# A change to a kernel

A Trainium2 kernel in raw Bass. Each change is traced through the code before it is run; then its result is given, and at the end why.

## The inputs

From the reference program:

~~~python
kernel_name = 'mk_hybrid_d1_jaxref_r4_43a904'
~~~

The reference program's inputs, by name, type and shape:

~~~text
L0_attn_a_x: float32 [2, 1024, 512]
L0_attn_a_W_qkv: float32 [1536, 512]
L0_attn_a_b_qkv: float32 [1536]
L0_attn_a_W_out: float32 [512, 512]
L0_attn_a_b_out: float32 [512]
L0_attn_b_w_qkv: float32 [512, 1536]
L0_attn_b_b_qkv: float32 [1536]
L0_attn_b_w_proj: float32 [512, 512]
L0_attn_b_b_proj: float32 [512]
L0_ffn_w_gate: float32 [2048, 512]
L0_ffn_w_up: float32 [2048, 512]
L0_ffn_w_down: float32 [512, 2048]
~~~

## The kernel

This version passes the check below. Parts that the changes do not touch are left out, as marked.

~~~python
from contextlib import ExitStack
import concourse.bass as bass
from concourse import mybir
F32 = mybir.dt.float32
F32R = mybir.dt.float32r
BF16 = mybir.dt.bfloat16
ALU = mybir.AluOpType
ACT = mybir.ActivationFunctionType
P = 128
BATCH, TOKENS, DIM, HIDDEN, HEADS = 2, 1024, 512, 2048, 16
LAYERS = 2
HEAD = DIM // HEADS
SCALE = float(HEAD) ** -0.5
EPS = 1e-5
KT = DIM // P
TT = TOKENS // P
CHUNK = 512
CT = CHUNK // P
CHUNKS = TOKENS // CHUNK
GH = P // HEAD
GROUPS = HEADS // GH
UNITS = GROUPS * CHUNKS
BLOCK = 256
BT = BLOCK // P
BLOCKS = HIDDEN // BLOCK
STEPS = BLOCKS * CHUNKS
SLOT = 1024
V_SLOTS, QK_SLOT0, WO_SLOT0, FFN_SLOT0 = (0, 1), 2, 2 + GROUPS, 4 + GROUPS
SLOTS = FFN_SLOT0 + 3 * BLOCKS
RING_SLOTS = 5
SHIFT_AT, SHIFT = WO_SLOT0, (-SLOTS) % RING_SLOTS
def place(i):
    return (i + (SHIFT if i >= SHIFT_AT else 0)) % RING_SLOTS
def slot_before(i):
    return max((j for j in range(i) if place(j) == place(i)), default=None)
def unit(u):
    return u // CHUNKS, u % CHUNKS
def key_tiles(u):
    return CT * (unit(u)[1] + 1)
def downs_after(s):
    return {0: (), STEPS - 2: (s - 1, s), STEPS - 1: (s,)}.get(s, (s - 1,))
def ring_order():
    yield from (("ln1", 0), ("ln1", 1), ("v", 0), ("v", 1), ("proj", 0))
    yield from (("ln1", 2), ("ln1", 3), ("v", 2), ("v", 3))
    for u in range(UNITS):
        if u:
            yield ("proj", u)
        yield from (("s1", u, s) for s in range(GH * CT))
        yield ("mt", u)
    yield from (("ln2", 0), ("ln2", 1))
    for x in range(STEPS):
        yield from (("gu", x, t) for t in range(BT))
        if x == 0:
            yield from (("ln2", 2), ("ln2", 3))
RING = {name: n for n, name in enumerate(ring_order())}
RING_USES = len(RING)
assert RING_USES % 2 == 0 and SLOTS % 2 == 0
J_BASE = [sum(key_tiles(v) for v in range(u)) for u in range(UNITS)]
KEY_STEPS = sum(key_tiles(u) for u in range(UNITS))
S2_STEPS = GH * KEY_STEPS
ROWS = TT + STEPS * CT
HID_TILES = STEPS * BT
STACKED = ((0, 2), (0, 3), (1, 2))
def block_kernel(nc, x_in, attn_w, ffn_w, qk_bias, row_bias, out):
    with ExitStack() as ctx:
        def sb(name, shape, dt=F32):
            return ctx.enter_context(nc.sbuf_tensor(name, shape, dt))
        def sem(name):
            return ctx.enter_context(nc.semaphore(name))
        x = sb("x", [P, TT, DIM])
        xt_hi = sb("xt_hi", [P, KT, TOKENS], F32R)
        xt_lo = sb("xt_lo", [P, KT, TOKENS], F32R)
        v = sb("v", [P, TT, DIM])
        attn = sb("attn", [P, GROUPS, TOKENS])
        kq_stack = sb("kq_stack", [P, 5, GH, CHUNK], F32R)
        k_stack = kq_stack[:, 0:3, :, :]
        q_stack = kq_stack[:, 3:5, :, :]
        h_parts = q_stack.rearrange("p b (s t) n -> p b s t n", s=2)
        prob = sb("prob", [P, 2, GH, CHUNK])
        silu = prob[:, 0, 0:2, :]
        hidden = prob[:, 1, 0:2, :]
        kq_parts = sb("kq_parts", [P, 4, CHUNK], F32R)
        mask_row = sb("mask_row", [P, TOKENS], BF16)
        xn = sb("xn", [P, 2, DIM])
        sum_out = xn[:, :, :].bitcast(BF16)
        w_hi = sb("w_hi", [P, RING_SLOTS, SLOT], F32R)
        w_lo = sb("w_lo", [P, RING_SLOTS, SLOT], F32R)
        w_stage = sb("w_stage", [P, 2, SLOT])
        recip = sb("recip", [P, CHUNK])
        bias_rows = sb("bias_rows", [P, 2, DIM])
        bias_qk = sb("bias_qk", [P, 2, GROUPS])
        ident = sb("ident", [P, P])
        ones = sb("ones", [P, HEAD])
        row_max = sb("row_max", [P, 2, GH * CT])
# ... lines 95 to 101 left out
        ring = [ctx.enter_context(nc.psum_tensor(f"ring{i}", [P, 2, CHUNK], F32)) for i in range(2)]
        bank = [ctx.enter_context(nc.psum_tensor(f"bank{i}", [P, CHUNK], F32)) for i in range(4)]
        out_bank, den_bank = bank[2], bank[3]
# ... lines 105 to 107 left out
        kq_stacked = [[sem(f"kq_stacked{n}_{h}") for h in range(GH)] for n in range(2)]
        max_stacked = [sem("max_stacked0"), sem("max_stacked1")]
        const_ready, w_split, w_hi_done = sem("const_ready"), sem("w_split"), sem("w_hi_done")
        rstd_ready, out_bias_added, mask_done = sem("rstd_ready"), sem("out_bias_added"), sem("mask_done")
        ring_full, s2_full, pv_done, rows_full = sem("ring_full"), sem("s2_full"), sem("pv_done"), sem("rows_full")
        xt_hi_ready, qk_hi_ready, prob_ready, silu_ready = (
            sem("xt_hi_ready"), sem("qk_hi_ready"), sem("prob_ready"), sem("silu_ready"))
        ring_drained, stats_done, var_ready, xn_ready = (
            sem("ring_drained"), sem("stats_done"), sem("var_ready"), sem("xn_ready"))
        max_ready, nm_hi_done, max_split, recip_done = (
            sem("max_ready"), sem("nm_hi_done"), sem("max_split"), sem("recip_done"))
        attn_ready, attn_hi_done, attn_split = sem("attn_ready"), sem("attn_hi_done"), sem("attn_split")
        h_hi_done, h_ready, rows_drained = sem("h_hi_done"), sem("h_ready"), sem("rows_drained")
        RING_CREDIT = 2
        def buffer_of(name):
            return ring[RING[name] % 2]
        def full(it, name):
            return it * RING_USES + RING[name] + 1
        def drained(it, name):
            return it * RING_USES + RING[name] + 1 + RING_CREDIT
        def buffer_free(it, name):
            return it * RING_USES + RING[name] - 1 + RING_CREDIT
        def stacked(it, u, each):
            return 16 * each * (it * (UNITS // 2) + u // 2 + 1)
        CONSTS = 5
        def wait_alone(eng, semaphore, value):
            if not isinstance(value, int):
                value = eng.snap(eng.to_reg(value))
            eng.wait_ge(const_ready, CONSTS)
            eng.wait_ge(semaphore, value)
        block = ctx.enter_context(nc.Block())
        @block.sync
        def _(sp):
            def load_weights(i, it, attn_src):
                if i >= 2 or it is not None:
                    wait_alone(sp, w_split, (0 if it is None else it * SLOTS) + i - 1)
                j = i % SLOTS
                src = attn_src[j] if j < FFN_SLOT0 else ffn_w[j - FFN_SLOT0]
                sp.dma_start(w_stage[:, j % 2, :], src).then_inc(w_loaded[j % 2], 16)
# ... lines 147 to 150 left out
                                 ).then_inc(bias_loaded, 16)
            def stack_qk(it, u):
                wait_alone(sp, ring_drained, drained(it, ("proj", u)))
                kb, qb = u % 3, 3 + u % 2
                for h in range(GH):
                    rows = slice(h * HEAD, (h + 1) * HEAD)
                    for n, (k, q) in enumerate(STACKED):
                        src = kq_parts[rows, k:q + 1:q - k, :].bitcast(F32)
                        dst = kq_stack[n * HEAD:(n + 1) * HEAD, kb:qb + 1:qb - kb, h, :].bitcast(F32)
                        sp.dma_start(dst, src).then_inc(kq_stacked[u % 2][h], 16)
            def stack_max(it, u):
                wait_alone(sp, max_split, it * UNITS + u + 1)
                for r, part in ((3 * HEAD, nm_hi), (3 * HEAD + 1, nm_lo)):
                    row = q_stack[r:r + 1, u % 2, :, :].rearrange("p h (t n) -> p (h t) n", n=P)
                    sp.dma_start(row.bitcast(F32), part[:, :].bitcast(F32)).then_inc(max_stacked[u % 2], 16)
            def tiles(rows, c):
                return rows.rearrange("(t p) d -> p t d", p=P)[:, c * CT:(c + 1) * CT, :]
            def load_x(batch):
# ... lines 169 to 176 left out
            with sp.Fori(0, BATCH) as b:
                with sp.Fori(0, LAYERS) as layer:
# ... lines 179 to 181 left out
                    stack_qk(it, 0)
                    load_weights(5, it, own)
                    load_weights(6, it, own)
                    stack_max(it, 0)
                    load_weights(7, it, own)
                    for u in range(1, UNITS):
                        stack_qk(it, u)
                        stack_max(it, u)
                        if u == UNITS - 2:
                            load_weights(8, it, own)
                    for i in range(9, 12):
                        load_weights(i, it, own)
                    wait_alone(sp, out_bias_added, it * TT + TT)
                    load_biases(1 - layer)
                    for i in range(12, SLOTS + 4):
# ... lines 197 to 209 left out
        def _(pool):
            def split_weights(it, i):
                j = i % SLOTS
                n = it * SLOTS + i
                wait_alone(pool, w_loaded[j % 2], (it * (SLOTS // 2) + i // 2 + 1) * 16)
                before = slot_before(j)
                if before is None and i >= SLOTS:
                    before = max(q for q in range(SLOTS) if place(q) == place(j))
                if before is not None:
                    after = last_product(before)
                    if after[0] == "rows":
                        wait_alone(pool, rows_full, it * ROWS + after[1] + 1)
                    else:
                        wait_alone(pool, ring_full, full(it, after))
                hi, lo, src = w_hi[:, place(j), :], w_lo[:, place(j), :], w_stage[:, j % 2, :]
                pool.tensor_scalar(hi, src, 1.0, 0.0, ALU.mult, ALU.add).then_inc(w_hi_done, 1)
                pool.wait_ge(w_hi_done, n + 1)
                pool.tensor_tensor(lo, src, hi.bitcast(F32), ALU.subtract).then_inc(w_split, 1)
            def last_product(i):
                if i in V_SLOTS:
                    return ("v", TT // 2 - 1)
                if i < WO_SLOT0:
                    return ("proj", (i - QK_SLOT0) * CHUNKS + CHUNKS - 1)
                if i < FFN_SLOT0:
# ... lines 234 to 261 left out
            with pool.Fori(0, BATCH * LAYERS) as it:
# ... lines 263 to 267 left out
                pool.wait_ge(xn_ready, it * 2 * TT + TT)
                pool.wait_ge(bias_loaded, it * 48 + 48)
                for t in range(TT):
                    pool.tensor_tensor(x[:, t, :], x[:, t, :], bias_rows[:, 1, :], ALU.add).then_inc(out_bias_added, 1)
                for u in range(UNITS):
                    mask_probs(it, u)
                    if u == 5:
                        split_weights(it, 6)
                    if u == 6:
                        for i in range(7, 11):
                            split_weights(it, i)
                for c in range(CHUNKS):
                    inverse_deviation(it, 1, c)
                for i in range(11, SLOTS + 2):
                    split_weights(it, i)
        @block.scalar
        def _(act):
            with act.Fori(0, BATCH * LAYERS) as it:
                def xt_to_hi(name):
                    r = name[1]
                    act.wait_ge(ring_full, full(it, name))
                    src = buffer_of(name)[:, :, :].rearrange("p t (k n) -> p k t n", n=P)
                    dst = xt_hi[:, :, 2 * r * P:(2 * r + 2) * P].rearrange("p k (t n) -> p k t n", n=P)
                    act.activation(dst, src, ACT.Copy).then_inc(xt_hi_ready, 1)
                def qk_to_hi(u):
                    g, _ = unit(u)
                    act.wait_ge(ring_full, full(it, ("proj", u)))
                    if u == 0:
                        act.wait_ge(bias_loaded, it * 48 + 48)
                    for w in range(2):
                        act.activation(kq_parts[:, 2 - 2 * w, :], buffer_of(("proj", u))[:, w, :], ACT.Identity,
                                       bias=bias_qk[:, w, g:g + 1]).then_inc(qk_hi_ready, 1)
# ... lines 300 to 312 left out
                qk_to_hi(0)
                xt_to_hi(("ln1", 2))
                xt_to_hi(("ln1", 3))
                for u in range(UNITS):
                    if u + 1 < UNITS:
                        qk_to_hi(u + 1)
                    exps(u)
                xt_to_hi(("ln2", 0))
                xt_to_hi(("ln2", 1))
# ... lines 322 to 331 left out
                        xt_to_hi(("ln2", 3))
        @block.vector
        def _(dve):
            dve.memset(k_stack[3 * HEAD:3 * HEAD + 2, :, :, :].bitcast(F32), 1.0).then_inc(ring_drained, 1)
            dve.memset(ones[:, :], 1.0).then_inc(ring_drained, 1)
            dve.wait_ge(const_ready, CONSTS)
            def iteration(it, b):
# ... lines 339 to 348 left out
                def normalise_pair(ln, r):
                    if r:
                        dve.wait_ge(ring_full, full(it, (f"ln{ln + 1}", r - 1)))
                    dve.wait_ge(rstd_ready, it * 2 * CHUNKS + ln * CHUNKS + 2 * r // CT + 1)
                    for t in (2 * r, 2 * r + 1):
                        dve.tensor_scalar(xn[:, t % 2, :], x[:, t, :], mean_var[:, t, 0:1], rstd[:, t:t + 1],
                                          ALU.subtract, ALU.mult).then_inc(xn_ready, 1)
                def xt_to_lo(ln, r):
                    name = (f"ln{ln + 1}", r)
                    dve.wait_ge(xt_hi_ready, it * TT + ln * (TT // 2) + r + 1)
                    for t in range(2):
                        cols = slice((2 * r + t) * P, (2 * r + t + 1) * P)
                        src = buffer_of(name)[:, t, :].rearrange("p (k n) -> p k n", n=P)
                        ins = dve.tensor_tensor(xt_lo[:, :, cols], src, xt_hi[:, :, cols].bitcast(F32), ALU.subtract)
                    ins.then_inc(ring_drained, 1)
                def take_v(r):
                    dve.wait_ge(ring_full, full(it, ("v", r)))
                    for t in range(2):
                        ins = dve.tensor_tensor(v[:, 2 * r + t, :], buffer_of(("v", r))[:, t, :], bias_rows[:, 0, :],
                                                ALU.add)
                    ins.then_inc(ring_drained, 1)
                def qk_to_lo(u):
                    g, _ = unit(u)
                    for w in range(2):
                        dve.wait_ge(qk_hi_ready, it * 2 * UNITS + 2 * u + w + 1)
                        part = 2 - 2 * w
                        ins = dve.scalar_tensor_tensor(kq_parts[:, part + 1, :], buffer_of(("proj", u))[:, w, :],
                                                       bias_qk[:, w, g:g + 1], kq_parts[:, part, :].bitcast(F32),
                                                       ALU.add, ALU.subtract)
                    ins.then_inc(ring_drained, 1)
                def maxima(u):
                    _, c = unit(u)
                    for s in range(GH * CT):
                        keys = (c * CT + s % CT + 1) * P
                        src = buffer_of(("s1", u, s))[:, :, :].rearrange("p b n -> p (b n)")
                        wait_alone(dve, ring_full, full(it, ("s1", u, s)))
                        ins = dve.tensor_tensor_reduce(
                            out=sum_out[:, s % 2, 0:keys], in0=src[:, 0:keys], in1=mask_row[:, TOKENS - keys:],
                            scale=1.0, scalar=-3.3e38, op0=ALU.add, op1=ALU.max,
                            accum_out=row_max[:, u % 2, s:s + 1])
                        ins.then_inc(ring_drained, 1)
                    dve.wait_ge(ring_full, full(it, ("mt", u)))
                    src = buffer_of(("mt", u))[0:GH * CT, 0, 0:P]
                    if u:
                        dve.wait_ge(max_stacked[(u - 1) % 2], stacked(it, u - 1, 2))
                    dve.tensor_scalar(nm_hi[:, :], src, -1.0, None, ALU.mult).then_inc(nm_hi_done, 1)
                    dve.wait_ge(nm_hi_done, it * UNITS + u + 1)
                    dve.scalar_tensor_tensor(nm_lo[:, :], src, -1.0, nm_hi[:, :].bitcast(F32), ALU.mult,
                                             ALU.subtract).then_inc(max_split, 1)
                    dve.wait_ge(max_split, it * UNITS + u + 1)
                    dve.tensor_copy(row_max[0:1, u % 2, 0:1], row_max[0:1, u % 2, 0:1]).then_inc(ring_drained, 1)
                def normalise_attn(u):
                    g, c = unit(u)
                    dve.wait_ge(pv_done, it * KEY_STEPS + J_BASE[u] + key_tiles(u))
                    if u:
                        dve.wait_ge(attn_ready, it * UNITS + u)
                    dve.reciprocal(recip[:, :], den_bank[:, :]).then_inc(recip_done, 1)
                    dve.wait_ge(recip_done, it * UNITS + u + 1)
                    dve.tensor_tensor(attn[:, g, c * CHUNK:(c + 1) * CHUNK], out_bank[:, :], recip[:, :], ALU.mult
                                      ).then_inc(attn_ready, 1)
# ... lines 409 to 445 left out
                chunk_stats(1)
                normalise_pair(0, 2)
                dve.wait_ge(bias_loaded, it * 48 + 48)
                take_v(0)
                take_v(1)
                qk_to_lo(0)
                normalise_pair(0, 3)
                xt_to_lo(0, 2)
                xt_to_lo(0, 3)
                take_v(2)
                take_v(3)
                maxima(0)
                for u in range(UNITS):
                    if u + 1 < UNITS:
                        qk_to_lo(u + 1)
                    if u:
                        normalise_attn(u - 1)
                    if u + 1 < UNITS:
                        maxima(u + 1)
                for u in range(UNITS - 1):
                    split_attn(u)
                normalise_attn(UNITS - 1)
# ... lines 468 to 493 left out
        def _(pe):
            pe.wait_ge(const_ready, CONSTS)
            pe.wait_ge(ring_drained, RING_CREDIT)
            def iteration(it):
                def three(dst, terms, last_inc=None):
                    n = len(terms)
                    for k, (ah, al, bh, bl) in enumerate(terms):
                        pe.matmul(dst, ah, bh, start=k == 0, stop=False)
                        pe.matmul(dst, ah, bl, start=False, stop=False)
                        ins = pe.matmul(dst, al, bh, start=False, stop=k == n - 1)
                    return ins
                def w_part(slot, cols):
                    i = place(slot)
                    return w_hi[:, i, cols], w_lo[:, i, cols]
                def xt_part(k, cols):
                    return xt_hi[:, k, cols], xt_lo[:, k, cols]
                def transpose_pair(ln, r):
                    name = (f"ln{ln + 1}", r)
                    pe.wait_ge(ring_drained, buffer_free(it, name))
                    pe.wait_ge(xn_ready, it * 2 * TT + ln * TT + 2 * r + 2)
                    for t in range(2):
                        for k in range(KT):
                            ins = pe.transpose(buffer_of(name)[:, t, k * P:(k + 1) * P], xn[:, t, k * P:(k + 1) * P],
                                               ident[:, :])
                    ins.then_inc(ring_full, 1)
                def v_pair(r):
                    pe.wait_ge(ring_drained, buffer_free(it, ("v", r)))
                    pe.wait_ge(ring_drained, drained(it, ("ln1", r)))
                    pe.wait_ge(w_split, it * SLOTS + V_SLOTS[1] + 1)
                    for t in range(2):
                        cols = slice((2 * r + t) * P, (2 * r + t + 1) * P)
                        terms = [(*xt_part(k, cols), *w_part(V_SLOTS[k // 2], slice(k % 2 * DIM, (k % 2 + 1) * DIM)))
                                 for k in range(KT)]
                        ins = three(buffer_of(("v", r))[:, t, :], terms)
                    ins.then_inc(ring_full, 1)
                def project_qk(u):
                    g, c = unit(u)
                    pe.wait_ge(ring_drained, buffer_free(it, ("proj", u)))
                    pe.wait_ge(ring_drained, drained(it, ("ln1", 2 * c + 1)))
                    pe.wait_ge(w_split, it * SLOTS + QK_SLOT0 + g + 1)
                    cols = slice(c * CHUNK, (c + 1) * CHUNK)
                    for w in range(2):
                        terms = [(*w_part(QK_SLOT0 + g, slice((2 * k + w) * P, (2 * k + w + 1) * P)), *xt_part(k, cols))
                                 for k in range(KT)]
                        ins = three(buffer_of(("proj", u))[:, w, :], terms)
                    ins.then_inc(ring_full, 1)
                def keys_of(u, chunk):
                    return (u - unit(u)[1] + chunk) % 3
                def scores(u, s):
                    _, c = unit(u)
                    h, t = divmod(s, CT)
                    if t == 0:
                        pe.wait_ge(kq_stacked[u % 2][h], stacked(it, u, len(STACKED)))
                    pe.wait_ge(ring_drained, buffer_free(it, ("s1", u, s)))
                    q = q_stack[0:3 * HEAD, u % 2, h, t * P:(t + 1) * P]
                    for kc in range(c + 1):
                        n = CHUNK if kc < c else (t + 1) * P
                        ins = pe.matmul(buffer_of(("s1", u, s))[:, kc, 0:n], q,
                                        k_stack[0:3 * HEAD, keys_of(u, kc), h, 0:n], start=True, stop=True)
                    ins.then_inc(ring_full, 1)
                def transpose_max(u):
                    pe.wait_ge(ring_drained, buffer_free(it, ("mt", u)))
                    pe.wait_ge(ring_drained, drained(it, ("s1", u, GH * CT - 1)))
                    pe.transpose(buffer_of(("mt", u))[0:GH * CT, 0, 0:P], row_max[:, u % 2, :], ident[:, :]
                                 ).then_inc(ring_full, 1)
                def scores_t(u, j, h):
                    _, c = unit(u)
                    n = GH * (J_BASE[u] + j) + h
                    off = max(0, j - CT * c) * P
                    if j == 0 and h == 0:
                        pe.wait_ge(max_stacked[u % 2], stacked(it, u, 2))
                    if n >= 2:
                        pe.wait_ge(prob_ready, it * S2_STEPS + n - 1)
                    rows = slice(0, 3 * HEAD + 2)
                    pe.matmul(bank[n % 2][:, off:], k_stack[rows, keys_of(u, j // CT), h, j % CT * P:(j % CT + 1) * P],
                              q_stack[rows, u % 2, h, off:], start=True, stop=True).then_inc(s2_full, 1)
                def weigh_values(u, j):
                    g, c = unit(u)
                    step = J_BASE[u] + j
                    last = j == key_tiles(u) - 1
                    d = j - CT * c
                    off = max(0, d) * P
                    pe.wait_ge(prob_ready, it * S2_STEPS + GH * (step + 1))
                    if d >= 0:
                        pe.wait_ge(mask_done, it * UNITS * CT + u * CT + d + 1)
                    if j == 0 and u:
                        pe.wait_ge(attn_ready, it * UNITS + u)
                    for dst, src in ((out_bank, None), (den_bank, ones)):
                        for h in range(GH):
                            rows = slice(h * HEAD, (h + 1) * HEAD)
                            a = v[:, j, g * P + h * HEAD:g * P + (h + 1) * HEAD] if src is None else src[:, :]
                            ins = pe.matmul(dst[rows, off:], a, prob[:, step % 2, h, off:], start=j == 0, stop=last,
                                            tile_position=(0, h * HEAD))
                    ins.then_inc(pv_done, 1)
                def project_out(t):
                    if t >= 2:
                        pe.wait_ge(rows_drained, it * ROWS + t - 1)
                    if t % CT == 0:
                        pe.wait_ge(attn_split, it * UNITS + (UNITS - 1 if t < CT else UNITS))
                        pe.wait_ge(w_split, it * SLOTS + WO_SLOT0 + 2)
                    cols = slice(t * P, (t + 1) * P)
                    terms = [(*xt_part(g, cols), *w_part(WO_SLOT0 + g // 2, slice(g % 2 * DIM, (g % 2 + 1) * DIM)))
                             for g in range(GROUPS)]
                    three(bank[t % 2][:, :], terms).then_inc(rows_full, 1)
# ... lines 598 to 611 left out
                def down(s):
# ... lines 613 to 616 left out
                    for t in range(CT):
# ... lines 618 to 620 left out
                        terms = [(h_parts[:, s % 2, 0, i, tok], h_parts[:, s % 2, 1, i, tok],
                                  *w_part(FFN_SLOT0 + 3 * b + 2, slice(i * DIM, (i + 1) * DIM))) for i in range(BT)]
                        three(bank[t][:, :], terms).then_inc(rows_full, 1)
                transpose_pair(0, 0)
                transpose_pair(0, 1)
                v_pair(0)
                v_pair(1)
                project_qk(0)
                transpose_pair(0, 2)
                transpose_pair(0, 3)
                v_pair(2)
                v_pair(3)
                for s in range(GH * CT):
                    scores(0, s)
                transpose_max(0)
                LEAD = 2 * GH
                for u in range(UNITS):
                    if u + 1 < UNITS:
                        project_qk(u + 1)
                    if u:
                        weigh_values(u - 1, key_tiles(u - 1) - 1)
                    steps = [(j, h) for j in range(key_tiles(u)) for h in range(GH)]
                    done = 0
                    for n, (j, h) in enumerate(steps):
                        scores_t(u, j, h)
                        if h == GH - 1 and j:
                            weigh_values(u, j - 1)
                        if u + 1 < UNITS and n + 1 >= LEAD:
                            upto = (n + 1 - LEAD) * GH * CT // (len(steps) - LEAD)
                            for s in range(done, upto):
                                scores(u + 1, s)
                            done = upto
                    if u + 1 < UNITS:
                        transpose_max(u + 1)
                weigh_values(UNITS - 1, key_tiles(UNITS - 1) - 1)
                for t in range(TT):
                    project_out(t)
                transpose_pair(1, 0)
# ... lines 659 to 670 left out
    def row_pairs(w):
        return np.asarray(w).reshape(2, 2, P, DIM).transpose(0, 2, 1, 3).reshape(2, P, SLOT)
# ... lines 673 to 690 left out
def kernel(**inputs):
# ... lines 692 to 696 left out
    args = [nc.dram_tensor(n, a.shape, mybir.dt.from_np(a.dtype), kind="ExternalInput").ap() for n, a in laid.items()]
    out = nc.dram_tensor("out", (BATCH, TOKENS, DIM), F32, kind="ExternalOutput").ap()
# ... lines 699 to 702 left out
~~~

## The check

Each version is built for the chip and then run in the instruction-level simulator with its race detector on. The run must end, and the outputs must be finite and agree with the reference within bounds. A version can fail by a data race, a semaphore race, a deadlock, NaN or inf, wrong values, a read of memory that it has not written, or a refusal by the build. The simulator fills memory that was never written with NaN and refuses most reads of bytes that still belong to an earlier tile.

## Change 1, to the kernel above

~~~diff
--- before.py
+++ after.py
@@ -27,10 +27,15 @@
 SLOT = 1024
 V_SLOTS, QK_SLOT0, WO_SLOT0, FFN_SLOT0 = (0, 1), 2, 2 + GROUPS, 4 + GROUPS
 SLOTS = FFN_SLOT0 + 3 * BLOCKS
-RING_SLOTS = 5
-SHIFT_AT, SHIFT = WO_SLOT0, (-SLOTS) % RING_SLOTS
+SPLIT_BESIDE = {1: (WO_SLOT0,), 4: (WO_SLOT0 + 1,), 5: (FFN_SLOT0,), 6: (FFN_SLOT0 + 1, FFN_SLOT0 + 2)}
+LOAD_BESIDE = {3: FFN_SLOT0, 5: FFN_SLOT0 + 1, 6: FFN_SLOT0 + 2}
+PLACES = 5
+LENT_PLACES = (0, 1)
+LENT_UNTIL = 5
+ATTN_PLACES = (*LENT_PLACES, 2, 3, 4, 2, 3, 4)
+FFN_PLACES = (2, 0, 1, 3, 4)
 def place(i):
-    return (i + (SHIFT if i >= SHIFT_AT else 0)) % RING_SLOTS
+    return ATTN_PLACES[i] if i < FFN_SLOT0 else FFN_PLACES[(i - FFN_SLOT0) % PLACES]
 def slot_before(i):
     return max((j for j in range(i) if place(j) == place(i)), default=None)
 def unit(u):
@@ -39,19 +44,38 @@
     return CT * (unit(u)[1] + 1)
 def downs_after(s):
     return {0: (), STEPS - 2: (s - 1, s), STEPS - 1: (s,)}.get(s, (s - 1,))
+def beside(u):
+    def s1(w):
+        first = EARLY if w < UNITS and unit(w)[1] else 0
+        return [("s1", w, s) for s in range(GH * CT)], first
+    if u + 1 >= UNITS:
+        return []
+    tiles, first = s1(u + 1)
+    if u < 0:
+        own = []
+        for n in range(CT):
+            own += [("v", CT + n), *tiles[n * GH:(n + 1) * GH]]
+        own.append(("mt", 0))
+        return own + s1(1)[0][:EARLY]
+    own = tiles[first:] + [("mt", u + 1)]
+    if u + 2 < UNITS and unit(u + 2)[1]:
+        ahead = s1(u + 2)[0][:EARLY]
+        own = own[:-1] + ahead[:1] + own[-1:] + ahead[1:]
+    return own
 def ring_order():
-    yield from (("ln1", 0), ("ln1", 1), ("v", 0), ("v", 1), ("proj", 0))
-    yield from (("ln1", 2), ("ln1", 3), ("v", 2), ("v", 3))
-    for u in range(UNITS):
-        if u:
-            yield ("proj", u)
-        yield from (("s1", u, s) for s in range(GH * CT))
-        yield ("mt", u)
+    yield from (("ln1", 0), ("ln1", 1), *(("v", t) for t in range(CT)), ("proj", 0))
+    yield from (("ln1", 2), ("ln1", 3), ("proj", 1))
+    for u in range(-1, UNITS):
+        if 0 <= u < UNITS - 2:
+            yield ("proj", u + 2)
+        yield from beside(u)
     yield from (("ln2", 0), ("ln2", 1))
     for x in range(STEPS):
         yield from (("gu", x, t) for t in range(BT))
         if x == 0:
             yield from (("ln2", 2), ("ln2", 3))
+TAIL = 3
+EARLY = 5
 RING = {name: n for n, name in enumerate(ring_order())}
 RING_USES = len(RING)
 assert RING_USES % 2 == 0 and SLOTS % 2 == 0
@@ -60,6 +84,8 @@
 S2_STEPS = GH * KEY_STEPS
 ROWS = TT + STEPS * CT
 HID_TILES = STEPS * BT
+K_BUFS, Q_BUFS = 4, 3
+PLACE_AT = (0, *range(K_BUFS + Q_BUFS - 1, K_BUFS + Q_BUFS + PLACES - len(LENT_PLACES)))
 STACKED = ((0, 2), (0, 3), (1, 2))
 def block_kernel(nc, x_in, attn_w, ffn_w, qk_bias, row_bias, out):
     with ExitStack() as ctx:
@@ -72,10 +98,11 @@
         xt_lo = sb("xt_lo", [P, KT, TOKENS], F32R)
         v = sb("v", [P, TT, DIM])
         attn = sb("attn", [P, GROUPS, TOKENS])
-        kq_stack = sb("kq_stack", [P, 5, GH, CHUNK], F32R)
-        k_stack = kq_stack[:, 0:3, :, :]
-        q_stack = kq_stack[:, 3:5, :, :]
-        h_parts = q_stack.rearrange("p b (s t) n -> p b s t n", s=2)
+        area = sb("area", [P, K_BUFS + Q_BUFS + PLACES - len(LENT_PLACES), 2 * SLOT], F32R)
+        kq_stack = area[:, 0:K_BUFS + Q_BUFS, :].rearrange("p b (h n) -> p b h n", h=GH)
+        k_stack = kq_stack[:, 0:K_BUFS, :, :]
+        q_stack = kq_stack[:, K_BUFS:, :, :]
+        h_parts = q_stack[:, 0:2, :, :].rearrange("p b (s t) n -> p b s t n", s=2)
         prob = sb("prob", [P, 2, GH, CHUNK])
         silu = prob[:, 0, 0:2, :]
         hidden = prob[:, 1, 0:2, :]
@@ -83,8 +110,6 @@
         mask_row = sb("mask_row", [P, TOKENS], BF16)
         xn = sb("xn", [P, 2, DIM])
         sum_out = xn[:, :, :].bitcast(BF16)
-        w_hi = sb("w_hi", [P, RING_SLOTS, SLOT], F32R)
-        w_lo = sb("w_lo", [P, RING_SLOTS, SLOT], F32R)
         w_stage = sb("w_stage", [P, 2, SLOT])
         recip = sb("recip", [P, CHUNK])
         bias_rows = sb("bias_rows", [P, 2, DIM])
@@ -109,6 +134,7 @@
         max_stacked = [sem("max_stacked0"), sem("max_stacked1")]
         const_ready, w_split, w_hi_done = sem("const_ready"), sem("w_split"), sem("w_hi_done")
         rstd_ready, out_bias_added, mask_done = sem("rstd_ready"), sem("out_bias_added"), sem("mask_done")
+        ones_ready = sem("ones_ready")
         ring_full, s2_full, pv_done, rows_full = sem("ring_full"), sem("s2_full"), sem("pv_done"), sem("rows_full")
         xt_hi_ready, qk_hi_ready, prob_ready, silu_ready = (
             sem("xt_hi_ready"), sem("qk_hi_ready"), sem("prob_ready"), sem("silu_ready"))
@@ -119,6 +145,10 @@
         attn_ready, attn_hi_done, attn_split = sem("attn_ready"), sem("attn_hi_done"), sem("attn_split")
         h_hi_done, h_ready, rows_drained = sem("h_hi_done"), sem("h_ready"), sem("rows_drained")
         RING_CREDIT = 2
+        def k_buffer(u):
+            return (u - 1) % K_BUFS
+        def q_buffer(u):
+            return u % Q_BUFS
         def buffer_of(name):
             return ring[RING[name] % 2]
         def full(it, name):
@@ -129,6 +159,9 @@
             return it * RING_USES + RING[name] - 1 + RING_CREDIT
         def stacked(it, u, each):
             return 16 * each * (it * (UNITS // 2) + u // 2 + 1)
+        def w_part(slot, cols):
+            at = PLACE_AT[place(slot)]
+            return area[:, at, cols], area[:, at, cols.start + SLOT:cols.stop + SLOT]
         CONSTS = 5
         def wait_alone(eng, semaphore, value):
             if not isinstance(value, int):
@@ -151,7 +184,7 @@
                                  ).then_inc(bias_loaded, 16)
             def stack_qk(it, u):
                 wait_alone(sp, ring_drained, drained(it, ("proj", u)))
-                kb, qb = u % 3, 3 + u % 2
+                kb, qb = k_buffer(u), K_BUFS + q_buffer(u)
                 for h in range(GH):
                     rows = slice(h * HEAD, (h + 1) * HEAD)
                     for n, (k, q) in enumerate(STACKED):
@@ -161,7 +194,7 @@
             def stack_max(it, u):
                 wait_alone(sp, max_split, it * UNITS + u + 1)
                 for r, part in ((3 * HEAD, nm_hi), (3 * HEAD + 1, nm_lo)):
-                    row = q_stack[r:r + 1, u % 2, :, :].rearrange("p h (t n) -> p (h t) n", n=P)
+                    row = q_stack[r:r + 1, q_buffer(u), :, :].rearrange("p h (t n) -> p (h t) n", n=P)
                     sp.dma_start(row.bitcast(F32), part[:, :].bitcast(F32)).then_inc(max_stacked[u % 2], 16)
             def tiles(rows, c):
                 return rows.rearrange("(t p) d -> p t d", p=P)[:, c * CT:(c + 1) * CT, :]
@@ -182,14 +215,16 @@
                     stack_qk(it, 0)
                     load_weights(5, it, own)
                     load_weights(6, it, own)
+                    stack_qk(it, 1)
                     stack_max(it, 0)
                     load_weights(7, it, own)
-                    for u in range(1, UNITS):
-                        stack_qk(it, u)
-                        stack_max(it, u)
-                        if u == UNITS - 2:
-                            load_weights(8, it, own)
-                    for i in range(9, 12):
+                    for u in range(UNITS - 1):
+                        if u + 2 < UNITS:
+                            stack_qk(it, u + 2)
+                        stack_max(it, u + 1)
+                        if u in LOAD_BESIDE:
+                            load_weights(LOAD_BESIDE[u], it, own)
+                    for i in range(11, 12):
                         load_weights(i, it, own)
                     wait_alone(sp, out_bias_added, it * TT + TT)
                     load_biases(1 - layer)
@@ -221,13 +256,15 @@
                         wait_alone(pool, rows_full, it * ROWS + after[1] + 1)
                     else:
                         wait_alone(pool, ring_full, full(it, after))
-                hi, lo, src = w_hi[:, place(j), :], w_lo[:, place(j), :], w_stage[:, j % 2, :]
+                if j >= FFN_SLOT0 and place(j) in LENT_PLACES and slot_before(j) in V_SLOTS:
+                    wait_alone(pool, s2_full, it * S2_STEPS + GH * J_BASE[LENT_UNTIL + 1])
+                hi, lo, src = *w_part(j, slice(0, SLOT)), w_stage[:, j % 2, :]
                 pool.tensor_scalar(hi, src, 1.0, 0.0, ALU.mult, ALU.add).then_inc(w_hi_done, 1)
                 pool.wait_ge(w_hi_done, n + 1)
                 pool.tensor_tensor(lo, src, hi.bitcast(F32), ALU.subtract).then_inc(w_split, 1)
             def last_product(i):
                 if i in V_SLOTS:
-                    return ("v", TT // 2 - 1)
+                    return ("v", TT - 1)
                 if i < WO_SLOT0:
                     return ("proj", (i - QK_SLOT0) * CHUNKS + CHUNKS - 1)
                 if i < FFN_SLOT0:
@@ -269,13 +306,12 @@
                 pool.wait_ge(bias_loaded, it * 48 + 48)
                 for t in range(TT):
                     pool.tensor_tensor(x[:, t, :], x[:, t, :], bias_rows[:, 1, :], ALU.add).then_inc(out_bias_added, 1)
+                wait_alone(pool, ring_full, full(it, ("v", TT - 1)))
+                pool.memset(k_stack[3 * HEAD:3 * HEAD + 2, 0, :, :].bitcast(F32), 1.0).then_inc(ones_ready, 1)
                 for u in range(UNITS):
                     mask_probs(it, u)
-                    if u == 5:
-                        split_weights(it, 6)
-                    if u == 6:
-                        for i in range(7, 11):
-                            split_weights(it, i)
+                    for i in SPLIT_BESIDE.get(u, ()):
+                        split_weights(it, i)
                 for c in range(CHUNKS):
                     inverse_deviation(it, 1, c)
                 for i in range(11, SLOTS + 2):
@@ -292,7 +328,10 @@
                 def qk_to_hi(u):
                     g, _ = unit(u)
                     act.wait_ge(ring_full, full(it, ("proj", u)))
-                    if u == 0:
+                    if u:
+                        for h in range(GH):
+                            act.wait_ge(kq_stacked[(u - 1) % 2][h], stacked(it, u - 1, len(STACKED)))
+                    else:
                         act.wait_ge(bias_loaded, it * 48 + 48)
                     for w in range(2):
                         act.activation(kq_parts[:, 2 - 2 * w, :], buffer_of(("proj", u))[:, w, :], ACT.Identity,
@@ -313,9 +352,10 @@
                 qk_to_hi(0)
                 xt_to_hi(("ln1", 2))
                 xt_to_hi(("ln1", 3))
+                qk_to_hi(1)
                 for u in range(UNITS):
-                    if u + 1 < UNITS:
-                        qk_to_hi(u + 1)
+                    if u + 2 < UNITS:
+                        qk_to_hi(u + 2)
                     exps(u)
                 xt_to_hi(("ln2", 0))
                 xt_to_hi(("ln2", 1))
@@ -332,7 +372,7 @@
                         xt_to_hi(("ln2", 3))
         @block.vector
         def _(dve):
-            dve.memset(k_stack[3 * HEAD:3 * HEAD + 2, :, :, :].bitcast(F32), 1.0).then_inc(ring_drained, 1)
+            dve.memset(k_stack[3 * HEAD:3 * HEAD + 2, 1:, :, :].bitcast(F32), 1.0).then_inc(ring_drained, 1)
             dve.memset(ones[:, :], 1.0).then_inc(ring_drained, 1)
             dve.wait_ge(const_ready, CONSTS)
             def iteration(it, b):
@@ -361,12 +401,10 @@
                         src = buffer_of(name)[:, t, :].rearrange("p (k n) -> p k n", n=P)
                         ins = dve.tensor_tensor(xt_lo[:, :, cols], src, xt_hi[:, :, cols].bitcast(F32), ALU.subtract)
                     ins.then_inc(ring_drained, 1)
-                def take_v(r):
-                    dve.wait_ge(ring_full, full(it, ("v", r)))
-                    for t in range(2):
-                        ins = dve.tensor_tensor(v[:, 2 * r + t, :], buffer_of(("v", r))[:, t, :], bias_rows[:, 0, :],
-                                                ALU.add)
-                    ins.then_inc(ring_drained, 1)
+                def take_v(t):
+                    dve.wait_ge(ring_full, full(it, ("v", t)))
+                    dve.tensor_tensor(v[:, t, :], buffer_of(("v", t))[:, 0, :], bias_rows[:, 0, :], ALU.add
+                                      ).then_inc(ring_drained, 1)
                 def qk_to_lo(u):
                     g, _ = unit(u)
                     for w in range(2):
@@ -376,17 +414,16 @@
                                                        bias_qk[:, w, g:g + 1], kq_parts[:, part, :].bitcast(F32),
                                                        ALU.add, ALU.subtract)
                     ins.then_inc(ring_drained, 1)
-                def maxima(u):
-                    _, c = unit(u)
-                    for s in range(GH * CT):
-                        keys = (c * CT + s % CT + 1) * P
-                        src = buffer_of(("s1", u, s))[:, :, :].rearrange("p b n -> p (b n)")
-                        wait_alone(dve, ring_full, full(it, ("s1", u, s)))
-                        ins = dve.tensor_tensor_reduce(
-                            out=sum_out[:, s % 2, 0:keys], in0=src[:, 0:keys], in1=mask_row[:, TOKENS - keys:],
-                            scale=1.0, scalar=-3.3e38, op0=ALU.add, op1=ALU.max,
-                            accum_out=row_max[:, u % 2, s:s + 1])
-                        ins.then_inc(ring_drained, 1)
+                def maximum(u, s):
+                    name = ("s1", u, s)
+                    keys = (unit(u)[1] * CT + s % CT + 1) * P
+                    src = buffer_of(name)[:, :, :].rearrange("p b n -> p (b n)")
+                    wait_alone(dve, ring_full, full(it, name))
+                    dve.tensor_tensor_reduce(
+                        out=sum_out[:, RING[name] % 2, 0:keys], in0=src[:, 0:keys], in1=mask_row[:, TOKENS - keys:],
+                        scale=1.0, scalar=-3.3e38, op0=ALU.add, op1=ALU.max,
+                        accum_out=row_max[:, u % 2, s:s + 1]).then_inc(ring_drained, 1)
+                def split_max(u):
                     dve.wait_ge(ring_full, full(it, ("mt", u)))
                     src = buffer_of(("mt", u))[0:GH * CT, 0, 0:P]
                     if u:
@@ -446,22 +483,21 @@
                 chunk_stats(1)
                 normalise_pair(0, 2)
                 dve.wait_ge(bias_loaded, it * 48 + 48)
-                take_v(0)
-                take_v(1)
+                for t in range(CT):
+                    take_v(t)
                 qk_to_lo(0)
                 normalise_pair(0, 3)
                 xt_to_lo(0, 2)
                 xt_to_lo(0, 3)
-                take_v(2)
-                take_v(3)
-                maxima(0)
-                for u in range(UNITS):
-                    if u + 1 < UNITS:
-                        qk_to_lo(u + 1)
-                    if u:
+                qk_to_lo(1)
+                take = {"v": take_v, "s1": maximum, "mt": split_max}
+                for u in range(-1, UNITS):
+                    if u > 0:
                         normalise_attn(u - 1)
-                    if u + 1 < UNITS:
-                        maxima(u + 1)
+                    if 0 <= u < UNITS - 2:
+                        qk_to_lo(u + 2)
+                    for what, *which in beside(u):
+                        take[what](*which)
                 for u in range(UNITS - 1):
                     split_attn(u)
                 normalise_attn(UNITS - 1)
@@ -502,9 +538,6 @@
                         pe.matmul(dst, ah, bl, start=False, stop=False)
                         ins = pe.matmul(dst, al, bh, start=False, stop=k == n - 1)
                     return ins
-                def w_part(slot, cols):
-                    i = place(slot)
-                    return w_hi[:, i, cols], w_lo[:, i, cols]
                 def xt_part(k, cols):
                     return xt_hi[:, k, cols], xt_lo[:, k, cols]
                 def transpose_pair(ln, r):
@@ -516,36 +549,34 @@
                             ins = pe.transpose(buffer_of(name)[:, t, k * P:(k + 1) * P], xn[:, t, k * P:(k + 1) * P],
                                                ident[:, :])
                     ins.then_inc(ring_full, 1)
-                def v_pair(r):
-                    pe.wait_ge(ring_drained, buffer_free(it, ("v", r)))
-                    pe.wait_ge(ring_drained, drained(it, ("ln1", r)))
+                def value_tile(t):
+                    pe.wait_ge(ring_drained, buffer_free(it, ("v", t)))
+                    pe.wait_ge(ring_drained, drained(it, ("ln1", t // 2)))
                     pe.wait_ge(w_split, it * SLOTS + V_SLOTS[1] + 1)
-                    for t in range(2):
-                        cols = slice((2 * r + t) * P, (2 * r + t + 1) * P)
-                        terms = [(*xt_part(k, cols), *w_part(V_SLOTS[k // 2], slice(k % 2 * DIM, (k % 2 + 1) * DIM)))
-                                 for k in range(KT)]
-                        ins = three(buffer_of(("v", r))[:, t, :], terms)
-                    ins.then_inc(ring_full, 1)
-                def project_qk(u):
+                    terms = [(*xt_part(k, slice(t * P, (t + 1) * P)),
+                              *w_part(V_SLOTS[k // 2], slice(k % 2 * DIM, (k % 2 + 1) * DIM))) for k in range(KT)]
+                    three(buffer_of(("v", t))[:, 0, :], terms).then_inc(ring_full, 1)
+                def project(u, w):
                     g, c = unit(u)
-                    pe.wait_ge(ring_drained, buffer_free(it, ("proj", u)))
-                    pe.wait_ge(ring_drained, drained(it, ("ln1", 2 * c + 1)))
-                    pe.wait_ge(w_split, it * SLOTS + QK_SLOT0 + g + 1)
+                    if w == 0:
+                        pe.wait_ge(ring_drained, buffer_free(it, ("proj", u)))
+                        pe.wait_ge(ring_drained, drained(it, ("ln1", 2 * c + 1)))
+                        pe.wait_ge(w_split, it * SLOTS + QK_SLOT0 + g + 1)
                     cols = slice(c * CHUNK, (c + 1) * CHUNK)
-                    for w in range(2):
-                        terms = [(*w_part(QK_SLOT0 + g, slice((2 * k + w) * P, (2 * k + w + 1) * P)), *xt_part(k, cols))
-                                 for k in range(KT)]
-                        ins = three(buffer_of(("proj", u))[:, w, :], terms)
-                    ins.then_inc(ring_full, 1)
+                    terms = [(*w_part(QK_SLOT0 + g, slice((2 * k + w) * P, (2 * k + w + 1) * P)), *xt_part(k, cols))
+                             for k in range(KT)]
+                    ins = three(buffer_of(("proj", u))[:, w, :], terms)
+                    if w == 1:
+                        ins.then_inc(ring_full, 1)
                 def keys_of(u, chunk):
-                    return (u - unit(u)[1] + chunk) % 3
+                    return k_buffer(u - unit(u)[1] + chunk)
                 def scores(u, s):
                     _, c = unit(u)
                     h, t = divmod(s, CT)
                     if t == 0:
                         pe.wait_ge(kq_stacked[u % 2][h], stacked(it, u, len(STACKED)))
                     pe.wait_ge(ring_drained, buffer_free(it, ("s1", u, s)))
-                    q = q_stack[0:3 * HEAD, u % 2, h, t * P:(t + 1) * P]
+                    q = q_stack[0:3 * HEAD, q_buffer(u), h, t * P:(t + 1) * P]
                     for kc in range(c + 1):
                         n = CHUNK if kc < c else (t + 1) * P
                         ins = pe.matmul(buffer_of(("s1", u, s))[:, kc, 0:n], q,
@@ -562,29 +593,32 @@
                     off = max(0, j - CT * c) * P
                     if j == 0 and h == 0:
                         pe.wait_ge(max_stacked[u % 2], stacked(it, u, 2))
+                        if u == 1:
+                            pe.wait_ge(ones_ready, it + 1)
                     if n >= 2:
                         pe.wait_ge(prob_ready, it * S2_STEPS + n - 1)
                     rows = slice(0, 3 * HEAD + 2)
                     pe.matmul(bank[n % 2][:, off:], k_stack[rows, keys_of(u, j // CT), h, j % CT * P:(j % CT + 1) * P],
-                              q_stack[rows, u % 2, h, off:], start=True, stop=True).then_inc(s2_full, 1)
-                def weigh_values(u, j):
+                              q_stack[rows, q_buffer(u), h, off:], start=True, stop=True).then_inc(s2_full, 1)
+                def weigh(u, j, what):
                     g, c = unit(u)
                     step = J_BASE[u] + j
-                    last = j == key_tiles(u) - 1
                     d = j - CT * c
                     off = max(0, d) * P
-                    pe.wait_ge(prob_ready, it * S2_STEPS + GH * (step + 1))
-                    if d >= 0:
-                        pe.wait_ge(mask_done, it * UNITS * CT + u * CT + d + 1)
-                    if j == 0 and u:
-                        pe.wait_ge(attn_ready, it * UNITS + u)
-                    for dst, src in ((out_bank, None), (den_bank, ones)):
-                        for h in range(GH):
-                            rows = slice(h * HEAD, (h + 1) * HEAD)
-                            a = v[:, j, g * P + h * HEAD:g * P + (h + 1) * HEAD] if src is None else src[:, :]
-                            ins = pe.matmul(dst[rows, off:], a, prob[:, step % 2, h, off:], start=j == 0, stop=last,
-                                            tile_position=(0, h * HEAD))
-                    ins.then_inc(pv_done, 1)
+                    if what == "values":
+                        pe.wait_ge(prob_ready, it * S2_STEPS + GH * (step + 1))
+                        if d >= 0:
+                            pe.wait_ge(mask_done, it * UNITS * CT + u * CT + d + 1)
+                        if j == 0 and u:
+                            pe.wait_ge(attn_ready, it * UNITS + u)
+                    for h in range(GH):
+                        rows = slice(h * HEAD, (h + 1) * HEAD)
+                        dst, a = ((out_bank, v[:, j, g * P + h * HEAD:g * P + (h + 1) * HEAD]) if what == "values"
+                                  else (den_bank, ones[:, :]))
+                        ins = pe.matmul(dst[rows, off:], a, prob[:, step % 2, h, off:], start=j == 0,
+                                        stop=j == key_tiles(u) - 1, tile_position=(0, h * HEAD))
+                    if what == "sums":
+                        ins.then_inc(pv_done, 1)
                 def project_out(t):
                     if t >= 2:
                         pe.wait_ge(rows_drained, it * ROWS + t - 1)
@@ -623,36 +657,41 @@
                         three(bank[t][:, :], terms).then_inc(rows_full, 1)
                 transpose_pair(0, 0)
                 transpose_pair(0, 1)
-                v_pair(0)
-                v_pair(1)
-                project_qk(0)
+                for t in range(CT):
+                    value_tile(t)
+                project(0, 0)
+                project(0, 1)
                 transpose_pair(0, 2)
                 transpose_pair(0, 3)
-                v_pair(2)
-                v_pair(3)
-                for s in range(GH * CT):
-                    scores(0, s)
-                transpose_max(0)
-                LEAD = 2 * GH
+                project(1, 0)
+                project(1, 1)
+                run = {"v": value_tile, "s1": scores, "mt": transpose_max}
+                for what, *which in beside(-1):
+                    run[what](*which)
                 for u in range(UNITS):
-                    if u + 1 < UNITS:
-                        project_qk(u + 1)
+                    if u + 2 < UNITS:
+                        project(u + 2, 0)
                     if u:
-                        weigh_values(u - 1, key_tiles(u - 1) - 1)
-                    steps = [(j, h) for j in range(key_tiles(u)) for h in range(GH)]
-                    done = 0
-                    for n, (j, h) in enumerate(steps):
-                        scores_t(u, j, h)
-                        if h == GH - 1 and j:
-                            weigh_values(u, j - 1)
-                        if u + 1 < UNITS and n + 1 >= LEAD:
-                            upto = (n + 1 - LEAD) * GH * CT // (len(steps) - LEAD)
-                            for s in range(done, upto):
-                                scores(u + 1, s)
-                            done = upto
-                    if u + 1 < UNITS:
-                        transpose_max(u + 1)
-                weigh_values(UNITS - 1, key_tiles(UNITS - 1) - 1)
+                        weigh(u - 1, key_tiles(u - 1) - 1, "values")
+                        weigh(u - 1, key_tiles(u - 1) - 1, "sums")
+                    if u + 2 < UNITS:
+                        project(u + 2, 1)
+                    others, done = beside(u), 0
+                    points = 4 * key_tiles(u) - TAIL
+                    for j in range(key_tiles(u)):
+                        for half, what in enumerate(("values", "sums")):
+                            for point in range(2):
+                                if point == 0:
+                                    for h in (2 * half, 2 * half + 1):
+                                        scores_t(u, j, h)
+                                elif j:
+                                    weigh(u, j - 1, what)
+                                upto = min(len(others), -(-(4 * j + 2 * half + point + 1) * len(others) // points))
+                                for name, *which in others[done:upto]:
+                                    run[name](*which)
+                                done = upto
+                weigh(UNITS - 1, key_tiles(UNITS - 1) - 1, "values")
+                weigh(UNITS - 1, key_tiles(UNITS - 1) - 1, "sums")
                 for t in range(TT):
                     project_out(t)
                 transpose_pair(1, 0)
~~~

### Trace

1. Hunks in order.
- Constants: `PLACES`, `LENT_PLACES`, `ATTN_PLACES`, `FFN_PLACES`, `SPLIT_BESIDE`, `LOAD_BESIDE` and a new `place`.
- `beside` and `ring_order`: new order of uses of the two ring buffers. v becomes eight single tiles, and proj runs two units ahead.
- `K_BUFS=4`, `Q_BUFS=3`, `PLACE_AT`; one `area` replaces `kq_stack`, `w_hi`, `w_lo`; `h_parts` uses q buffers 0 and 1.
- New semaphore `ones_ready`; `k_buffer`, `q_buffer`, `w_part`.
- sync: `stack_qk` and `stack_max` take the new buffers; `stack_qk(it, 1)` moves early; loads 8 to 10 move.
- gpsimd: an extra `s2_full` wait, `last_product` for V, a memset of k buffer 0, splits beside units.
- scalar: `kq_stacked` waits in `qk_to_hi`, two units ahead.
- vector: memset of `1:`, `take_v` per tile, `maximum`, `split_max`, a loop over `beside`.
- tensor: `value_tile`, `project`, `keys_of`, `scores`, `scores_t`, `weigh`, and the new main loop.

2. Sizes and operands. Before: `kq_stack` 5 × 8192 B, plus `w_hi` and `w_lo` at 5 × 4096 B each, 81920 B in all. Now `area` has 4+3+5-2 = 10 entries of 2048 × 4 B, 81920 B. No growth. The gpsimd memset targets SBUF, partitions 96 and 97, which is legal memory for it. No gpsimd instruction gains a PSUM operand.

3. Ring count and parity. 8 ln + 8 v + 8 proj + 128 s1 + 8 mt + 32 gu = 192, even. First indices: ln1 0,1 at 0,1; v 0..3 at 2..5; proj 0 at 6; ln1 2,3 at 7,8; proj 1 at 9; v 4 at 10; s1(0,0..3) at 11..14; v 5 at 15; v 6 at 20; v 7 at 25. PE, vector and `ring_order` all walk `beside(u)`, with proj u+2 before it. In the last trip `beside(7)` is empty, and the upto of 0 runs nothing. The orders agree.

4. Buffer reuse between units. `stack_qk(u+2)` writes q buffer (u+2)%3, last read by unit u-1, and k buffer (u+1)%4, which holds unit u-2's keys, last read by unit u-1. PE issues proj u+2 after every `scores_t` of u-1, matmuls complete in program order per the Trainium skill's TensorE page, and the DMA waits for `drained(it, ("proj", u))`. A middle trip, u=3: unit 5 takes k0 and q2; k0 held unit 1 and q2 unit 2. Closed. The strided slice is 3:5:1 for u=0, 0:6:5 for u=1 and 2:6:3 for u=7, all selecting two buffers.

5. kq_parts reuse. Unit u+1's hi parts overwrite the source of unit u's stacking DMAs. `act.wait_ge(kq_stacked[(u - 1) % 2][h], ...)` for all four h, each at 16·3 per use, closes this before the write, and the lo write follows `qk_hi_ready`.

6. Lent places. `PLACE_AT` = (0, 6, 7, 8, 9). Slot 0 has place 0, so it lives in `area[:, 0]`, which is k buffer 0. Slot 1 lives in `area[:, 6]`, which is q buffer 2. Is each left alone until v tile 7 has been computed? For q buffer 2 the first writer is `stack_qk(it, 2)`, which waits for proj 2. In `ring_order` that follows all of `beside(-1)`, v 7 included. Closed for slot 1.

7. The same question for k buffer 0. `k_buffer(1)` = (1-1)%4 = 0, so `stack_qk(it, 1)` has kb=0, qb=5. Its destination is `kq_stack[n * HEAD:(n + 1) * HEAD, 0:6:5, h, :]`: partitions 0..95 of `area[:, 0]`, all 2048 columns over the four h. Those hold slot 0's hi half (columns 0..1023) and lo half (1024..2047).
The readers are `value_tile(t)` for k=0,1: `*w_part(V_SLOTS[k // 2], ...)`, giving `area[:, 0, cols]` and its lo half on 128 partitions. Tiles 4..7 are in `beside(-1)`, issued after `project(1, 1)`.

8. What could order those? `stack_qk` waits only for `drained(0, ("proj", 1))` = 9+1+2 = 12. Vector reaches 12 in `qk_to_lo(1)`, before its first `take` of v 4 (which gives 13). At 12 nothing says that v 4 to v 7 have been computed. v 7 at index 25 needs `buffer_free` = 26, far later.
Earlier sync waits: `stack_qk(it, 0)` waits for drained proj 0 = 9; `load_weights(5)` for `w_split` ≥ 4; `load_weights(6)` for ≥ 5, slots 0..4. Slot 4 has place 4 with no `slot_before` and i < SLOTS, so its split waits for no v product. `wait_alone` adds only `const_ready`. Both helpers and the order load 6, `stack_qk(it, 1)`, `stack_max(it, 0)` are printed, so the DMA can issue before unit 0's maxima are split.

9. Could PE be held the other way, so that v tiles follow by design? That would still overwrite their weights. `value_tile` waits for `buffer_free`, `drained(ln1)` and `w_split`, never for `kq_stacked[1]`. The neighbouring `scores(0, s)` wait for `kq_stacked[0]` alone. Hence write and reads have no order either way. The gpsimd memset of rows 96 and 97 does wait for `full(it, ("v", TT - 1))`, but it covers other partitions and gates no DMA.

10. Remaining splits. Slot 6 (place 3) waits proj 3 and runs after mask unit 1; slot 7 (place 4) waits proj 5 after unit 4; slot 8 (place 2) waits proj 7 after unit 5. PE issues these in trips 1, 3 and 5. Slots 9 and 10 wait v 7 and `s2_full` for units 0..5, the last users of k0 and q2. Loads 8, 9 and 10 wait for `w_split` 7, 8 and 9, all reached earlier. No cycle shows.

11. Iteration edge. Slot 31 has place 3, and slot 3 of the next iteration follows it there; slot 3's split has no product wait in the printed helper. The calls that split slots 2 to 5 and `inverse_deviation` are left out, so this stays undecided.

12. Ones. Vector fills k buffers 1..3; gpsimd refills buffer 0 and `ones_ready` gates unit 1's first `scores_t`. Unit 0 reads k buffer 3 only. Closed.

13. Weighing. The fault of steps 7 to 9 exists in every iteration: a DMA into `area[:, 0]`, partitions 0..95, unordered with the matmuls of v tiles 4..7. Damaged values would be a consequence, but the race detector should meet the unordered pair first. The forecast is a data race.

Verdict before the run: it fails with a data race (chance of passing: 5 in 100).

### Result

The version failed with a data race.

~~~text
RaceCondition: Single-core race (core 0)
WRITE(area) without proper synchronization with prior op READ(area) which is PE instruction #131, but this WRITE is only synchronized with PE instructions through #128. The current op is SDMA packets on HWDGE queue of SP (qSPDynamicHW) engines 0,1,2,3,4,5,6,7,8,9,10,11,12,13,14,15 (#24 on engine 0).
Prior Instruction I-4764 :  PE Matmult out=[dt.float32@ring0_set:[[1024, 128], [1, 512]]] in=[dt.float32r@area_set:[[20480, 128], [1, 512]], dt.float32r@xt_lo_set+512:[[4096, 128], [1, 128]]] start_tensor_calc=False stop_tensor_calc=False tile_size=(128, 128) tile_position=(0, 0) 
Current Instruction I-142 :  SP DMACopy wait:S[ring_drained]>=R[SP_SP_tmp_136_snap_138] out=[dt.float32@area_set:[[20480, 32], [10240, 2], [1, 512]]] in=[dt.float32@kq_parts_set:[[2048, 32], [1024, 2], [1, 512]]] queue=qSPDynamicHW mode=Copy oob_is_err=True cce_op=AluOpType.bypass single_packet=False ant_dge_precooked=False  update:S[kq_stacked1_0]+=16
~~~

## Trying a fix

Steps 7 to 9 found it. The message's Matmult reads area at offset 0 with xt_lo+512, so it belongs to v tile 4 in ring0. The DMACopy, ending in kq_stacked1_0, is stack_qk(it, 1), which waits on ring_drained. It needs v tile 7 in ring_full.

~~~diff
--- before.py
+++ after.py
@@ -185,4 +185,6 @@
             def stack_qk(it, u):
                 wait_alone(sp, ring_drained, drained(it, ("proj", u)))
+                if u == 1:
+                    wait_alone(sp, ring_full, full(it, ("v", TT - 1)))
                 kb, qb = k_buffer(u), K_BUFS + q_buffer(u)
                 for h in range(GH):
~~~

ring_full reaches that count only after v tile 7, so every read of slot 0 precedes the DMA. No cycle shows: PE runs v 4 to 7 and unit 0's scores on kq_stacked0, and first needs kq_stacked1 after mt 0. SP's next stack_max(it, 0) is needed later still. No space or increment is added. The main risk is step 11: slot 3 now follows slot 31, and its left-out call may lack an order. Chance of passing: 86 in 100.

The patched version failed with a data race.

~~~text
RaceCondition: Serialization hazard (Pool instruction with Q7 core 6 writing SBUF partitions 96-111 then Pool instruction with Q7 core 0 writing SBUF partitions 96-111): the earlier instruction is Pool instruction #32 and engine Pool is only synchronized with Pool instructions through #23 when the current instruction issues; two Q7 cores both reading, or both writing, the same 16 SBUF partitions at the same time can corrupt data and hang the Pool engine (seen on trn2 hardware). Make the Pool engine wait for the earlier instruction's completion before it issues the current one.
Earlier instruction:
I-737 :  PL TensorTensor out=[dt.float32@x_set+3584:[[4096, 128], [1, 512]]] in=[dt.float32@x_set+3584:[[4096, 128], [1, 512]], dt.float32@bias_rows_set+512:[[1024, 128], [1, 512]]] op=AluOpType.add  update:S[out_bias_added]++1
Current instruction:
[cut]
~~~

### A second try, on top of the first

The first fault is gone and one it hid now shows. The earlier instruction, #32, is the bias add for t = 7 (x_set+3584 is 7 × 512), where core 6 serves partitions 96 to 111. Pool is synchronized only through #23. The current instruction is cut, but a core 0 write there fits the change's new memset: it starts at partition 96, so cores count from there. Its ring_full wait reports PE's work, not Pool's. The memset needs the eighth out_bias_added increment of its iteration. The reverse slip follows: mask_probs(it, 0), left out, likely works over all 128 partitions while core 0 may still be writing there, so Pool also needs ones_ready. Both waits belong around the memset, where each hazard begins and ends.

~~~diff
--- before.py
+++ after.py
@@ -309,6 +309,8 @@
                 for t in range(TT):
                     pool.tensor_tensor(x[:, t, :], x[:, t, :], bias_rows[:, 1, :], ALU.add).then_inc(out_bias_added, 1)
+                pool.wait_ge(out_bias_added, it * TT + TT)
                 wait_alone(pool, ring_full, full(it, ("v", TT - 1)))
                 pool.memset(k_stack[3 * HEAD:3 * HEAD + 2, 0, :, :].bitcast(F32), 1.0).then_inc(ones_ready, 1)
+                pool.wait_ge(ones_ready, it + 1)
                 for u in range(UNITS):
                     mask_probs(it, u)
~~~

Pool adds TT = 8 increments and one memset increment per iteration, so it * TT + TT and it + 1 are exactly reached by instructions already issued. Neither wait can deadlock, and the memset is closed on both sides. No increment or space is added. What remains is the left-out code: the splits of slots 2 to 5 at an iteration's edge, and mask_probs. Neither has been reached by a run so far. Chance of passing: 82 in 100.

The patched version passed the check.

The pass confirms both fixes in the simulator; the patched version was not run on a chip. The patch cures both faults. It gives up the overlap of unit 1's stacking with v 4 to 7; SP's next instruction group, `stack_max(it, 0)`, waits for mt 0, which comes after v 7 in any case. Moving `stack_qk(it, 1)` below `stack_max(it, 0)` would likely order the stacking too. The wait on `ones_ready` rests on a guess at the left-out `mask_probs`, and no run tested it alone.

## Why change 1 failed

The deciding rule comes from the code: a lent place may be overwritten only after its last reader. Before the change `kq_stack` was apart from `w_hi` and `w_lo`, so a stacking DMA could not touch V weights, whenever the v products ran. On a chip (not run) v tiles could be computed from q/k data, since v 7 needs drained 26, long after the DMA may start.

The second fault has its own rule. In a Pool compute instruction the Q7 cores are counted from the operand's start partition, so a memset that starts at partition 96 gives core 0 partitions that core 6 serves in a 128-partition instruction. By the Trainium skill's GPSIMD page, consecutive Pool instructions are no barrier between cores, so Pool has to wait for its own earlier completion. Before the change the vector engine wrote all the ones, once, at the start.

The trace in hindsight. Steps 6 to 9 decided the first fault. Ring indices, the 192 total, 12, 13, 26, places and bytes recount correctly.

The second fault was missed. Step 2 asked only whether the memset's memory is legal for gpsimd, and step 12's "Closed" looked at PE alone. Neither compared its start partition with the bias adds just before it on Pool.

Step 4 is false for odd u: "last read by unit u-1". Unit 1's keys in its own example (u=3) are read by unit 1 only, because unit 2 starts a new group; its closure stands.

Step 9: `scores(0, s)` wait "for `kq_stacked[0]` alone" is false: they also wait for `ring_drained` at `buffer_free`. The memset "gates no DMA" is too wide: slot 6's split follows it on Pool's queue, and load 8 waits for `w_split` 7.

Step 11 rested on left-out lines. The patched version keeps the same places, so the simulator met no race there; a chip is not settled.

To carry over. When a rotating buffer is lent to weights at an iteration's start, compute which unit first writes it, and check that its own wait, or one before it on its queue, orders this write after the last product reading the weights, especially when the same change moves those products later. When work moves to gpsimd on a few partitions, compare its start partition with its neighbours on that engine, and wait for their completion where two cores would meet.
